# Attention row-maximum path: computing the negated maxima and sending them to the query stack become two steps, and the sends move to another DMA queue

A Trainium2 kernel in raw Bass, reviewed for correctness before it was run.

## The reference

~~~python
import numpy as np
import jax
import jax.numpy as jnp
def _softmax(x, axis=-1):
    return jax.nn.softmax(x, axis=axis)
def _gelu(x):
    return jax.nn.gelu(x, approximate=True)
def _silu(x):
    return jax.nn.silu(x)
def _sigmoid(x):
    return jax.nn.sigmoid(x)
def _layernorm(x, axis=-1, eps=1e-05):
    m = jnp.mean(x, axis=axis, keepdims=True)
    v = jnp.var(x, axis=axis, keepdims=True)
    return (x - m) / jnp.sqrt(v + eps)
def _scatter_add(tgt, idx, src, axis=0):
    return tgt.at[idx].add(src)
def _segment_sum(src, seg, n):
    return jax.ops.segment_sum(src, seg, n)
kernel_name = 'mk_xattn_ffn_d1_seqx_r4_8a5a5f'
def setup_inputs(seed: int=0):
    np.random.seed(seed)
    _w = jnp.asarray
    def _rec_inputs():
        import jax
        import jax.numpy as jnp
        _rk = jax.random.key(seed)
        x = -0.0002928 + 1 * jax.random.normal(jax.random.fold_in(_rk, 1), (8, 512, 256), jnp.float32)
        _lenS = 512 - jax.random.randint(jax.random.fold_in(_rk, 7), (8,), 0, max(1, 512 // 4) + 1, jnp.int32)
        _lenS2 = 512 - jax.random.randint(jax.random.fold_in(_rk, 8), (8,), 0, max(1, 512 // 4) + 1, jnp.int32)
        _ctx_1024P = jax.random.normal(jax.random.fold_in(_rk, 11), (8, 16, 256), jnp.float32)
        _ctx_1024c = jax.random.dirichlet(jax.random.fold_in(_rk, 511), 0.3 * jnp.ones((16,), jnp.float32), (8, 512))
        _ctx_1024t = jnp.einsum('bsk,bkd->bsd', _ctx_1024c, _ctx_1024P)
        _ctx_1024t = _ctx_1024t * jax.lax.rsqrt(jnp.mean(jnp.square(_ctx_1024t)) + 1e-12) * 0.953939
        ctx_1024 = -1.39393e-06 + 0.999914 * (_ctx_1024t + 0.3 * jax.random.normal(jax.random.fold_in(_rk, 611), (8, 512, 256), jnp.float32))
        return (x, ctx_1024)
    x, ctx_1024 = _rec_inputs()
    def _L0_xattn_setup():
        import jax, jax.numpy as jnp
        import numpy as np
        EPS_BACKEND = 1e-06
        NORM_EPS = 1e-06
        NUM_HEADS = 4
        def _mlstm_forward(q, k, v, ig_kernel, ig_bias, fg_kernel, fg_bias, outnorm_weight):
            B, S, E = q.shape
            NH = ig_bias.shape[0]
            DH = E // NH
            gate_input = jnp.concatenate([q, k, v], axis=-1)
            igate = gate_input @ ig_kernel + ig_bias
            fgate = gate_input @ fg_kernel + fg_bias
            qh = q.reshape(B, S, NH, DH).transpose(0, 2, 1, 3)
            kh = k.reshape(B, S, NH, DH).transpose(0, 2, 1, 3)
            vh = v.reshape(B, S, NH, DH).transpose(0, 2, 1, 3)
            ig = igate.transpose(0, 2, 1)
            fg = fgate.transpose(0, 2, 1)
            log_fg = jax.nn.log_sigmoid(fg)
            cums = jnp.concatenate([jnp.zeros((B, NH, 1), log_fg.dtype), jnp.cumsum(log_fg, axis=-1)], axis=-1)
            fg_mat = cums[..., :, None] - cums[..., None, :]
            mask = jnp.tril(jnp.ones((S + 1, S + 1), bool))
            fg_mat = jnp.where(mask, fg_mat, -jnp.inf)[..., 1:, 1:]
            log_D = fg_mat + ig[..., None, :]
            max_log_D = jnp.max(log_D, axis=-1, keepdims=True)
            D = jnp.exp(log_D - max_log_D)
            qk = jnp.einsum('bnsd,bntd->bnst', qh, kh) / jnp.sqrt(jnp.float32(DH))
            C = qk * D
            normalizer = jnp.maximum(jnp.abs(C.sum(-1, keepdims=True)), jnp.exp(-max_log_D))
            h = jnp.einsum('bnst,bntd->bnsd', C / (normalizer + EPS_BACKEND), vh)
            h = h.transpose(0, 2, 1, 3)
            mean = h.mean(-1, keepdims=True)
            var = h.var(-1, keepdims=True)
            hn = (h - mean) * jax.lax.rsqrt(var + NORM_EPS) * outnorm_weight
            return hn.reshape(B, S, E)
        key = jax.random.key(seed)
        ks = jax.random.split(key, 8)
        B, S, E, NH = (2, 512, 256, NUM_HEADS)
        DH = E // NH
        q = jax.random.normal(ks[0], (B, S, E), jnp.float32)
        k = jax.random.normal(ks[1], (B, S, E), jnp.float32)
        v = jax.random.normal(ks[2], (B, S, E), jnp.float32)
        ig_kernel = jax.random.normal(ks[3], (3 * E, NH), jnp.float32) * 0.02
        fg_kernel = jax.random.normal(ks[4], (3 * E, NH), jnp.float32) * 0.02
        ig_bias = jax.random.normal(ks[5], (NH,), jnp.float32) * 0.1
        fg_bias = jnp.linspace(3.0, 6.0, NH, dtype=jnp.float32)
        outnorm_weight = jnp.ones((NH, DH), jnp.float32)
        return {'q': q, 'k': k, 'v': v, 'ig_kernel': ig_kernel, 'ig_bias': ig_bias, 'fg_kernel': fg_kernel, 'fg_bias': fg_bias, 'outnorm_weight': outnorm_weight}
    _L0_xattn_all = _L0_xattn_setup()
    _L0_xattn_in = {k: v for k, v in _L0_xattn_all.items() if k in ('ig_kernel', 'ig_bias', 'fg_kernel', 'fg_bias', 'outnorm_weight')}
    del _L0_xattn_all
    def _L0_ffn_setup():
        import jax, jax.numpy as jnp
        import numpy as np
        B, S, D, H, M, E, K = (4, 256, 256, 16, 2, 8, 2)
        KD = D // H
        F = 2 * D
        EPS = 1e-06
        def _ln(x, g, b):
            m = jnp.mean(x, axis=-1, keepdims=True)
            v = jnp.mean(jnp.square(x - m), axis=-1, keepdims=True)
            return (x - m) * jax.lax.rsqrt(v + EPS) * g + b
        key = jax.random.key(seed)
        ks = jax.random.split(key, 12)
        r = lambda i, shape: jax.random.normal(ks[i], shape, jnp.float32) * 0.02
        return {'x': jax.random.normal(ks[0], (B, S, D), jnp.float32), 'ln1_g': jnp.ones((D,), jnp.float32), 'ln1_b': jnp.zeros((D,), jnp.float32), 'ln2_g': jnp.ones((D,), jnp.float32), 'ln2_b': jnp.zeros((D,), jnp.float32), 'mha_wq': r(1, (M, D, H, KD)), 'mha_bq': jnp.zeros((M, H, KD), jnp.float32), 'mha_wk': r(2, (M, D, H, KD)), 'mha_bk': jnp.zeros((M, H, KD), jnp.float32), 'mha_wv': r(3, (M, D, H, KD)), 'mha_bv': jnp.zeros((M, H, KD), jnp.float32), 'mha_wo': r(4, (M, H, KD, D)), 'mha_bo': jnp.zeros((M, D), jnp.float32), 'mha_rw': r(5, (D, M)), 'mha_rb': jnp.zeros((M,), jnp.float32), 'ffn_rw': r(6, (D, E)), 'ffn_rb': jnp.zeros((E,), jnp.float32), 'fw1': r(7, (E, D, F)), 'fw2': r(8, (E, F, D))}
    _L0_ffn_all = _L0_ffn_setup()
    _L0_ffn_in = {k: v for k, v in _L0_ffn_all.items() if k in ('ln1_g', 'ln1_b', 'ln2_g', 'ln2_b', 'mha_wq', 'mha_bq', 'mha_wk', 'mha_bk', 'mha_wv', 'mha_bv', 'mha_wo', 'mha_bo', 'mha_rw', 'mha_rb', 'ffn_rw', 'ffn_rb', 'fw1', 'fw2')}
    del _L0_ffn_all
    return {'x': x, 'ctx_1024': ctx_1024, 'L0_xattn_ig_kernel': _L0_xattn_in['ig_kernel'], 'L0_xattn_ig_bias': _L0_xattn_in['ig_bias'], 'L0_xattn_fg_kernel': _L0_xattn_in['fg_kernel'], 'L0_xattn_fg_bias': _L0_xattn_in['fg_bias'], 'L0_xattn_outnorm_weight': _L0_xattn_in['outnorm_weight'], 'L0_ffn_ln1_g': _L0_ffn_in['ln1_g'], 'L0_ffn_ln1_b': _L0_ffn_in['ln1_b'], 'L0_ffn_ln2_g': _L0_ffn_in['ln2_g'], 'L0_ffn_ln2_b': _L0_ffn_in['ln2_b'], 'L0_ffn_mha_wq': _L0_ffn_in['mha_wq'], 'L0_ffn_mha_bq': _L0_ffn_in['mha_bq'], 'L0_ffn_mha_wk': _L0_ffn_in['mha_wk'], 'L0_ffn_mha_bk': _L0_ffn_in['mha_bk'], 'L0_ffn_mha_wv': _L0_ffn_in['mha_wv'], 'L0_ffn_mha_bv': _L0_ffn_in['mha_bv'], 'L0_ffn_mha_wo': _L0_ffn_in['mha_wo'], 'L0_ffn_mha_bo': _L0_ffn_in['mha_bo'], 'L0_ffn_mha_rw': _L0_ffn_in['mha_rw'], 'L0_ffn_mha_rb': _L0_ffn_in['mha_rb'], 'L0_ffn_ffn_rw': _L0_ffn_in['ffn_rw'], 'L0_ffn_ffn_rb': _L0_ffn_in['ffn_rb'], 'L0_ffn_fw1': _L0_ffn_in['fw1'], 'L0_ffn_fw2': _L0_ffn_in['fw2']}
def reference(x, ctx_1024, L0_xattn_ig_kernel, L0_xattn_ig_bias, L0_xattn_fg_kernel, L0_xattn_fg_bias, L0_xattn_outnorm_weight, L0_ffn_ln1_g, L0_ffn_ln1_b, L0_ffn_ln2_g, L0_ffn_ln2_b, L0_ffn_mha_wq, L0_ffn_mha_bq, L0_ffn_mha_wk, L0_ffn_mha_bk, L0_ffn_mha_wv, L0_ffn_mha_bv, L0_ffn_mha_wo, L0_ffn_mha_bo, L0_ffn_mha_rw, L0_ffn_mha_rb, L0_ffn_ffn_rw, L0_ffn_ffn_rb, L0_ffn_fw1, L0_ffn_fw2):
    import jax
    import jax.numpy as jnp
    def _L0_xattn_ref(q, k, v, ig_kernel, ig_bias, fg_kernel, fg_bias, outnorm_weight):
        import jax, jax.numpy as jnp
        import numpy as np
        EPS_BACKEND = 1e-06
        NORM_EPS = 1e-06
        NUM_HEADS = 4
        def _mlstm_forward(q, k, v, ig_kernel, ig_bias, fg_kernel, fg_bias, outnorm_weight):
            B, S, E = q.shape
            NH = ig_bias.shape[0]
            DH = E // NH
            gate_input = jnp.concatenate([q, k, v], axis=-1)
            igate = gate_input @ ig_kernel + ig_bias
            fgate = gate_input @ fg_kernel + fg_bias
            qh = q.reshape(B, S, NH, DH).transpose(0, 2, 1, 3)
            kh = k.reshape(B, S, NH, DH).transpose(0, 2, 1, 3)
            vh = v.reshape(B, S, NH, DH).transpose(0, 2, 1, 3)
            ig = igate.transpose(0, 2, 1)
            fg = fgate.transpose(0, 2, 1)
            log_fg = jax.nn.log_sigmoid(fg)
            cums = jnp.concatenate([jnp.zeros((B, NH, 1), log_fg.dtype), jnp.cumsum(log_fg, axis=-1)], axis=-1)
            fg_mat = cums[..., :, None] - cums[..., None, :]
            mask = jnp.tril(jnp.ones((S + 1, S + 1), bool))
            fg_mat = jnp.where(mask, fg_mat, -jnp.inf)[..., 1:, 1:]
            log_D = fg_mat + ig[..., None, :]
            max_log_D = jnp.max(log_D, axis=-1, keepdims=True)
            D = jnp.exp(log_D - max_log_D)
            qk = jnp.einsum('bnsd,bntd->bnst', qh, kh) / jnp.sqrt(jnp.float32(DH))
            C = qk * D
            normalizer = jnp.maximum(jnp.abs(C.sum(-1, keepdims=True)), jnp.exp(-max_log_D))
            h = jnp.einsum('bnst,bntd->bnsd', C / (normalizer + EPS_BACKEND), vh)
            h = h.transpose(0, 2, 1, 3)
            mean = h.mean(-1, keepdims=True)
            var = h.var(-1, keepdims=True)
            hn = (h - mean) * jax.lax.rsqrt(var + NORM_EPS) * outnorm_weight
            return hn.reshape(B, S, E)
        return _mlstm_forward(q, k, v, ig_kernel, ig_bias, fg_kernel, fg_bias, outnorm_weight)
    def _L0_ffn_ref(x, ln1_g, ln1_b, ln2_g, ln2_b, mha_wq, mha_bq, mha_wk, mha_bk, mha_wv, mha_bv, mha_wo, mha_bo, mha_rw, mha_rb, ffn_rw, ffn_rb, fw1, fw2):
        import jax, jax.numpy as jnp
        import numpy as np
        B, S, D, H, M, E, K = (4, 256, 256, 16, 2, 8, 2)
        KD = D // H
        F = 2 * D
        EPS = 1e-06
        def _ln(x, g, b):
            m = jnp.mean(x, axis=-1, keepdims=True)
            v = jnp.mean(jnp.square(x - m), axis=-1, keepdims=True)
            return (x - m) * jax.lax.rsqrt(v + EPS) * g + b
        n1 = _ln(x, ln1_g, ln1_b)
        mha_probs = jax.nn.softmax(jnp.mean(n1, axis=1) @ mha_rw + mha_rb, axis=-1)
        q = jnp.einsum('btd,mdhk->mbhtk', n1, mha_wq) + mha_bq[:, None, :, None, :]
        kk = jnp.einsum('btd,mdhk->mbhtk', n1, mha_wk) + mha_bk[:, None, :, None, :]
        v = jnp.einsum('btd,mdhk->mbhtk', n1, mha_wv) + mha_bv[:, None, :, None, :]
        scores = jnp.einsum('mbhtk,mbhsk->mbhts', q, kk) / jnp.sqrt(jnp.float32(KD))
        attn = jax.nn.softmax(scores, axis=-1)
        ctx = jnp.einsum('mbhts,mbhsk->mbthk', attn, v)
        mha_out = jnp.einsum('mbthk,mhkd->mbtd', ctx, mha_wo) + mha_bo[:, None, None, :]
        x = x + jnp.einsum('mbtd,bm->btd', mha_out, mha_probs)
        n2 = _ln(x, ln2_g, ln2_b)
        ffn_probs = jax.nn.softmax(jnp.mean(n2, axis=1) @ ffn_rw + ffn_rb, axis=-1)
        topk_p, topk_i = jax.lax.top_k(ffn_probs, K)
        topk_p = topk_p / jnp.sum(topk_p, axis=-1, keepdims=True)
        sw1 = fw1[topk_i]
        sw2 = fw2[topk_i]
        h = jax.nn.gelu(jnp.einsum('btd,bkdf->bktf', n2, sw1), approximate=False)
        eo = jnp.einsum('bktf,bkfd->bktd', h, sw2)
        return x + jnp.einsum('bktd,bk->btd', eo, topk_p)
    x = x + _L0_xattn_ref(_layernorm(x, axis=-1), ctx_1024, ctx_1024, L0_xattn_ig_kernel, L0_xattn_ig_bias, L0_xattn_fg_kernel, L0_xattn_fg_bias, L0_xattn_outnorm_weight)
    x = x + _L0_ffn_ref(_layernorm(x, axis=-1), L0_ffn_ln1_g, L0_ffn_ln1_b, L0_ffn_ln2_g, L0_ffn_ln2_b, L0_ffn_mha_wq, L0_ffn_mha_bq, L0_ffn_mha_wk, L0_ffn_mha_bk, L0_ffn_mha_wv, L0_ffn_mha_bv, L0_ffn_mha_wo, L0_ffn_mha_bo, L0_ffn_mha_rw, L0_ffn_mha_rb, L0_ffn_ffn_rw, L0_ffn_ffn_rb, L0_ffn_fw1, L0_ffn_fw2)
    return x
_drawn_inputs = setup_inputs
def setup_inputs(seed=0):
    import zlib
    import numpy as np
    out = dict(_drawn_inputs(seed))
    spreads = {'L0_xattn_outnorm_weight': (1.0, 0.2),
     'L0_ffn_ln1_g': (1.0, 0.6),
     'L0_ffn_ln1_b': (0.0, 0.739),
     'L0_ffn_ln2_g': (1.0, 0.6),
     'L0_ffn_ln2_b': (0.0, 1.674),
     'L0_ffn_mha_bq': (0.0, 0.8),
     'L0_ffn_mha_bk': (0.0, 2.0),
     'L0_ffn_mha_bv': (0.0, 0.591),
     'L0_ffn_mha_bo': (0.0, 0.525),
     'L0_ffn_mha_rb': (0.0, 2.0),
     'L0_ffn_ffn_rb': (0.0, 0.763)}
    factors = {'L0_xattn_ig_bias': 64.0,
     'L0_ffn_mha_wq': 8.0,
     'L0_ffn_mha_wk': 8.0,
     'L0_ffn_mha_wv': 8.0,
     'L0_ffn_mha_wo': 4.731,
     'L0_ffn_mha_rw': 8.0,
     'L0_ffn_ffn_rw': 4.834,
     'L0_ffn_fw1': 2.711}
    for name, (base, spread) in spreads.items():
        noise = np.random.default_rng([zlib.crc32(name.encode()), seed]).standard_normal(out[name].shape)
        drawn = base * np.exp(spread * noise) if base else spread * noise
        out[name] = jnp.asarray(drawn.astype(out[name].dtype))
    for name, factor in factors.items():
        out[name] = (out[name] * factor).astype(out[name].dtype)
    return out
~~~

## The kernel before

This version passed the check below.

Parts that the change does not touch are left out, as marked.

~~~python
from contextlib import ExitStack
import numpy as np
import concourse.bass as bass
from concourse import mybir
F32 = mybir.dt.float32
BF16 = mybir.dt.bfloat16
U32 = mybir.dt.uint32
ALU = mybir.AluOpType
ACT = mybir.ActivationFunctionType
AX = mybir.AxisListType.X
P = 128
ENGINES = ("pe", "act", "dve", "pool", "sp")
class Point:
    def __init__(self, sem_name, region, count, unit):
        self.sem_name, self.region, self.count, self.unit = sem_name, region, count, unit
class Queues:
    def __init__(self):
        self.items = {e: {} for e in ENGINES}
        self.counts = {}
        self.region = None
    def enter(self, region):
        self.region = region
# ... lines 23 to 26 left out
    def put(self, engine, fn, *waits):
        point = self._point(engine, 1)
        self.items[engine].setdefault(self.region, []).append((fn, [w for w in waits if w is not None], point))
        return point
    def dma(self, engine, stream, fn, *waits):
        point = self._point(stream, 16)
        self.items[engine].setdefault(self.region, []).append((fn, [w for w in waits if w is not None], point))
# ... lines 34 to 36 left out
class Stage:
    def __init__(self, pieces, pause):
        self.pieces, self.pause, self.left, self.over = pieces, pause, 0, False
    def tick(self):
        if self.left == 0 and not self.over:
            try:
                self.left = next(self.pieces) or self.pause
# ... lines 44 to 63 left out
def build(nc, d, out):
    B, S, E = d["x"].shape
    NT = S // P
    KC = E // P
    NH = d["ig_bias"].shape[0]
    DH = E // NH
    NG = NH * NT
    M, _, H, KD = d["wq"].shape
    HC = P // KD
    NX = d["ffn_rb"].shape[0]
    FF = d["fw1"].shape[2]
    FC = FF // P
    TOPK = 2
    QUAD = 4
    NQ = M * H // QUAD
    TERMS_K = (0, 0, 1, 1, 0, 2)
    TERMS_Q = (0, 1, 0, 1, 2, 0)
    KROWS = len(TERMS_K) * KD
    VW = KD + 1
    q = Queues()
    ctx = ExitStack()
    with ctx:
        def sb(name, shape, dt=F32):
            return ctx.enter_context(nc.sbuf_tensor(name, shape, dt))
        psum = ctx.enter_context(nc.psum_tensor("psum", [P, 8, 512], F32))
# ... lines 89 to 125 left out
        AW = NH * (DH + 1)
# ... lines 127 to 141 left out
        kst = sb("kst", [P, M * H, S], BF16)
        qst = sb("qst", [P, M * H, S], BF16)
        vst = sb("vst", [P, NT, M * H, VW])
        mpc = sb("mpc", [P, M])
        mx = sb("mx", [P, M * H, NT])
        mrow = sb("mrow", [QUAD * NT, 2, 2, P], BF16)
        prob = sb("prob", [P, 2, QUAD, S])
        ctxs = sb("ctxs", [P, S])
        rden = sb("rden", [P, NT, QUAD])
        cx = sb("cx", [P, NT, M, H * KD])
        x2k = sb("x2k", [P, NT, E])
# ... lines 153 to 174 left out
        parts_dram = nc.dram_tensor("parts_dram", (2, M, KC, 3, P, S), BF16, kind="Internal").ap()
        def sem(name):
            return ctx.enter_context(nc.semaphore(name))
        q.enter("setup")
        def load(stream, dst, src):
            return q.dma("sp", stream, lambda e, b: e.dma_start(dst, src, allow_slow_non_contiguous=True))
        ldk0 = load("first_ctx", kin[:], d["ctx_1024"][0].rearrange("(t p) n -> p t n", p=P))
        ldx0 = load("first_x", xin[:], d["x"][0].rearrange("(t p) n -> p t n", p=P))
# ... lines 183 to 209 left out
        consts = q.put("pool", lambda e, b: e.memset(vst[:, :, :, KD:KD + 1], 1.0))
        q.put("dve", lambda e, b: e.memset(kst[KROWS:KROWS + 2, :, :], 1.0))
        q.put("dve", lambda e, b: e.memset(psum[:, 6, :], 0.0))
        for h in range(NH):
# ... lines 214 to 219 left out
        def tr(out_, in_, n, *waits):
            return q.put("pe", lambda e, b: e.transpose(out_, in_, ident[0:n, 0:n]), *waits)
        def act(out_, in_, f, *waits, **kw):
            return q.put("act", lambda e, b: e.activation(out_, in_, f, **kw), *waits)
        def tt(eng, out_, a, c, op, *waits):
            return q.put(eng, lambda e, b: e.tensor_tensor(out_, a, c, op), *waits)
# ... lines 226 to 262 left out
        def softmax(sc, v, p1):
            p2 = red(sc.sm[:, 0:1], v[:], ALU.max, p1)
            p3 = ts("dve", v[:], v[:], sc.sm[:, 0:1], None, ALU.subtract, None, p2)
            p4 = act(v[:], v[:], ACT.Exp, p3)
            p5 = red(sc.sm[:, 1:2], v[:], ALU.add, p4)
            p6 = q.put("dve", lambda e, b: e.reciprocal(sc.sm[:, 2:3], sc.sm[:, 1:2]), p5)
            return ts("dve", v[:], v[:], sc.sm[:, 2:3], None, ALU.mult, None, p6)
        def stage_a(ahead, late, x_free, n1T_free, stack_free, vst_free, result):
            ldk = ldk0 if ahead == 0 else q.dma("sp", "load_ctx", lambda e, b: e.dma_start(
                kin[:], d["ctx_1024"][bass.ds(b + ahead, 1)].rearrange("o (t p) n -> p (o t) n", p=P)))
            vcopy = copy("pool", vaug[:, :, :, 0:DH], kin[:].rearrange("p t (h d) -> p t h d", h=NH), ldk)
            yield
            kTd = []
            for c in range(KC):
                kTd.append(chunk_to_columns(kin, c, lambda c, ps, w: act(kT[:, c, :], ps, ACT.Copy, w), ldk))
                yield
            while x_free and not x_free[0]:
                yield
            ldx = ldx0 if ahead == 0 else q.dma("sp", "load_x", lambda e, b: e.dma_start(
                xin[:], d["x"][bass.ds(b + ahead, 1)].rearrange("o (t p) n -> p (o t) n", p=P)), *(x_free or ()))
            yield 5
# ... lines 284 to 292 left out
            for c in range(KC):
                qTd.append(chunk_to_columns(qn, c, lambda c, ps, w: act(qT[:, c, :], ps, ACT.Copy, w), qdone))
                yield
            gates = []
            for g in range(2):
# ... lines 298 to 300 left out
                for c in range(KC):
                    last = mm(psum[0:NH, bk_, :], wgate[:, c, g, :], qT[:, c, :], False, c == KC - 1, *qTd)
                gates.append(act((gi, gf)[g], psum[0:NH, bk_, :], ACT.Identity, last, bias=gbias[:, g:g + 1]))
                ring.free(bk_, gates[-1])
                yield
            igd, fgd = gates
            a1 = act(ga, gf, ACT.Abs, fgd)
            a2 = act(ga, ga, ACT.Exp, a1, scale=-1.0)
            a3 = act(ga, ga, ACT.Ln, a2, bias=onecol[0:NH, :])
            yield
            lfd = stt(lf, gf, 0.0, ga, ALU.min, ALU.subtract, a3)
# ... lines 312 to 327 left out
            for h in range(NH):
# ... lines 329 to 331 left out
                for c in range(NT):
                    last = act(cmat[:, h, c * P:(c + 1) * P], psum[:, bg, c * P:(c + 1) * P], ACT.Exp, w, cold,
                               gends[-1], bias=cols[:, 0, c, h:h + 1], scale=-1.0)
                ring.free(bg, last)
# ... lines 336 to 345 left out
            yield
            act(dec[:, 0, 1:NT, :], dec[:, 0, 1:NT, :], ACT.Exp, dd)
            act(dec[:, 1, 0:NT - 1, :], dec[:, 1, 0:NT - 1, :], ACT.Exp)
            act(dec[:, 2, 1:NT - 1, :], dec[:, 2, 1:NT - 1, :], ACT.Exp)
            decd = act(dec[:, 3, :, :], dec[:, 3, :, :], ACT.Exp)
            wsc = ts("dve", dec[:, 1, 0:NT - 1, :], dec[:, 1, 0:NT - 1, :], DH ** -0.5, None, ALU.mult, None, decd)
            vw = tt("pool", vdec, vaug[:, 0:NT - 1],
# ... lines 353 to 414 left out
            numf = num.rearrange("p c h n -> p (c h) n")
            n_ = act(nrm[:, 1, :], numf[:, :, DH], ACT.Abs, *numd)
            n0 = tt("dve", nrm[:, 0, :], nrm[:, 1, :], dec[:, 3].rearrange("p c h -> p (c h)"), ALU.max, n_, decd)
            n1_ = ts("dve", nrm[:, 0, :], nrm[:, 0, :], 1e-6, None, ALU.add, None, n0)
# ... lines 419 to 426 left out
            yield 2
            sq = act(hs, hh, ACT.Square, hc)
            yield 2
            v1 = red(hm[:, 1, :], hs, ALU.add, sq)
            v2 = ts("dve", hm[:, 2, :], hm[:, 1, :], 1.0 / DH, 1e-6, ALU.mult, ALU.add, v1)
            v3 = power(hm[:, 3, :], hm[:, 2, :], NG, v2)
            hv = hh.rearrange("p (c h) n -> p c (h n)", c=NT)
            hw = tt("pool", hs.rearrange("p (c h) n -> p c (h n)", c=NT), hv,
                    onw[:].unsqueeze(1).to_broadcast([P, NT, E]), ALU.mult, v1, *late)
            yield
            yield
            hn = tt("dve", hh, hs, over_head(hm[:, 3, :]), ALU.mult, v3, hw)
            yield
            x2d = tt("pool", xin[:], xin[:], hv, ALU.add, hn)
            yield
            yield
            mo = moments(sa, xin, x2d)
            r0 = ts("dve", sa.rstd[:, 0, :], sa.mv[:, :, 1], 1e-5, None, ALU.add, None, mo)
            r1 = power(sa.rstd[:, 1, :], sa.rstd[:, 0, :], NT, r0)
            yield 3
            r2 = tt("dve", sa.rstd[:, 2, :], sa.mv[:, :, 1], sa.rstd[:, 1, :], ALU.mult, r1)
            r3 = tt("dve", sa.rstd[:, 2, :], sa.rstd[:, 2, :], sa.rstd[:, 1, :], ALU.mult, r2)
            r4 = ts("dve", sa.rstd[:, 2, :], sa.rstd[:, 2, :], 1e-6, None, ALU.add, None, r3)
            r5 = power(sa.rstd[:, 3, :], sa.rstd[:, 2, :], NT, r4)
            r6 = tt("pool", sa.rstd[:, 3, :], sa.rstd[:, 3, :], sa.rstd[:, 1, :], ALU.mult, r5)
            yield 3
            for t in range(NT):
                n1d = ts("dve", qn[:, t, :], xin[:, t, :], sa.mv[:, t, 0:1], sa.rstd[:, 3, t:t + 1],
                         ALU.subtract, ALU.mult, r6)
            yield
            n1Td = []
            for c in range(KC):
                n1Td.append(chunk_to_columns(qn, c, lambda c, ps, w: act(
                    n1T[:, c, :], ps, ACT.Identity, w, *n1T_free, *late, scale=ln1[:, 0, c:c + 1], bias=ln1[:, 1, c:c + 1],
                    accum_out=sa.msum[:, c:c + 1]), n1d))
                yield
            if late:
                n1Td.append(ts("dve", bqs[:], bq[:], KD ** -0.5, None, ALU.mult, None, *late))
            slot_free = [None, None]
            n = 0
            for m in range(M):
                for which, (w_, bias_, scale_) in enumerate(((wk, bk, 1.0), (wq, bqs, KD ** -0.5))):
                    sts = []
                    for c in range(KC):
                        sl = n % 2
                        n += 1
                        bp, free = ring.take()
                        for kc in range(KC):
                            w = mm(psum[:, bp, :], w_[:, kc, m, c * P:(c + 1) * P], n1T[:, kc, :], kc == 0, kc == KC - 1,
                                   *n1Td, *late, *free)
                        f1 = act(proj[:, sl, :], psum[:, bp, :], ACT.Identity, w, slot_free[sl], bias=bias_[:, m, c:c + 1],
                                 scale=scale_)
                        f2 = act(parts[:, sl, 0, :], psum[:, bp, :], ACT.Identity, w, slot_free[sl],
                                 bias=bias_[:, m, c:c + 1], scale=scale_)
                        ring.free(bp, f2)
                        yield 1
                        g2 = tt("dve", resid[:, sl, :], proj[:, sl, :], parts[:, sl, 0, :], ALU.subtract, f1, f2)
                        g3 = copy("dve", parts[:, sl, 1, :], resid[:, sl, :], g2)
                        g4 = tt("dve", parts[:, sl, 2, :], resid[:, sl, :], parts[:, sl, 1, :], ALU.subtract, g3)
                        slot_free[sl] = q.dma("sp", f"store_{sl}", lambda e, b, m=m, c=c, sl=sl, which=which: e.dma_start(
                            parts_dram[which, m, c].rearrange("j p s -> p j s"), parts[:, sl, :, :]), g4)
                        sts.append(slot_free[sl])
                        yield 1
                    if m == 0:
                        while stack_free and not stack_free[0]:
                            yield
                        result[which] = load_stack(which, 0, *sts, *(stack_free or ()))
                if m == 0:
                    while vst_free and not vst_free[0]:
                        yield
                    for pt in range(NT // 2):
                        project_v(0, pt, *n1Td, *(vst_free or ()))
                        yield
                    bcd = mean_columns(sa, *n1Td)
                    yield
                    p1 = logits(sa, mp, rw, rb, M, bcd)
                    softmax(sa, mp, p1)
                    yield
        def load_stack(which, m, *waits):
            for i, j in enumerate((TERMS_K, TERMS_Q)[which]):
                for c in range(KC):
                    ld = q.dma("sp", f"stack_{which}_{m}", lambda e, b, c=c, i=i, j=j: e.dma_start(
                        (kst, qst)[which][i * KD:(i + 1) * KD, m * H + c * HC:m * H + (c + 1) * HC, :],
                        parts_dram[which, m, c, j].rearrange("(h k) s -> k h s", k=KD)), *waits)
            return ld
        def project_v(m, pt, *waits):
            bvb, free = ring.take()
            for i in range(2):
                t = 2 * pt + i
                for kc in range(KC):
                    w = mm(psum[:, bvb, i * H * KD:(i + 1) * H * KD], n1T[:, kc, t * P:(t + 1) * P], wv[:, kc, m, :],
                           kc == 0, kc == KC - 1, *waits, *free)
            v_ = psum[:, bvb, :].rearrange("p (t h k) -> p t h k", t=2, k=KD)
            for i in range(2):
                vd = tt("dve", vst[:, 2 * pt + i, m * H:(m + 1) * H, 0:KD], v_[:, i],
                        bv[:, m].rearrange("p (h k) -> p h k", k=KD), ALU.add, w)
            ring.free(bvb, vd)
            return w, vd
        def stage_c(behind, points):
            for t in range(NT):
                xfd = ts("dve", x3[:, t, :], x2k[:, t, :], mk[:, 0, t:t + 1], mk[:, 1, t:t + 1], ALU.subtract, ALU.mult)
            x3a = tt("pool", x3[:], x3[:], bmix[:].unsqueeze(1).to_broadcast([P, NT, E]), ALU.add, xfd)
            points["bmix_read"] = x3a
            cxTd = []
            for m in range(M):
                for c in range(KC):
                    cxTd.append(chunk_to_columns(cx[:, :, m, :], c, lambda c, ps, w, m=m: act(
                        cxT[:, m, c, :], ps, ACT.Copy, w)))
            points["cx_read"] = cxTd[-1]
            yield
            for t in range(NT):
                bw, free = ring.take()
                k = 0
                for m in range(M):
                    for c in range(KC):
                        w = mm(psum[:, bw, 0:E], cxT[:, m, c, t * P:(t + 1) * P], wo[:, m, c, :], k == 0,
                               k == M * KC - 1, *cxTd, *free)
                        k += 1
                x3d = tt("dve", x3[:, t, :], x3[:, t, :], psum[:, bw, 0:E], ALU.add, w, x3a)
                ring.free(bw, x3d)
                yield 2
            wo_read = w
            accd = tt("dve", acc[:], x3[:], x2k[:], ALU.add, x3d)
            points["x2k_read"] = accd
            mo = moments(se, x3, x3d)
            r0 = ts("dve", se.rstd[:, 0, :], se.mv[:, :, 1], 1e-6, None, ALU.add, None, mo)
            r1 = power(se.rstd[:, 1, :], se.rstd[:, 0, :], NT, r0)
            yield
            for t in range(NT):
                n2d = ts("dve", x3[:, t, :], x3[:, t, :], se.mv[:, t, 0:1], se.rstd[:, 1, t:t + 1],
                         ALU.subtract, ALU.mult, r1, accd)
            yield
            n2Td = []
            for c in range(KC):
                n2Td.append(chunk_to_columns(x3, c, lambda c, ps, w: act(
                    n2T[:, c, :], ps, ACT.Identity, w, scale=ln2[:, 0, c:c + 1], bias=ln2[:, 1, c:c + 1],
                    accum_out=se.msum[:, c:c + 1]), n2d))
                yield
            bcd = mean_columns(se, *n2Td)
            yield
            p1 = logits(se, ep, fr, fb, NX, bcd)
            p4 = softmax(se, ep, p1)
            yield
            p5 = q.put("dve", lambda e, b: e.max(top[:], ep[:]), p4)
            topd = q.put("dve", lambda e, b: e.max_index(topi[:], top[:], ep[:]), p5)
            p6 = red(se.sm[:, 3:4], top[:, 0:TOPK], ALU.add, p5)
            p7 = q.put("dve", lambda e, b: e.reciprocal(se.sm[:, 3:4], se.sm[:, 3:4]), p6)
            gated = ts("dve", gate[:], top[:, 0:TOPK], se.sm[:, 3:4], None, ALU.mult, None, p7)
            yield 6
            def fetch(k, tag, dst, src, *waits):
                def fn(e, b):
                    x_ = e.value_load(topi[0:1, k:k + 1], min_val=0, max_val=NX - 1)
                    return e.dma_start(dst[:], src[bass.ds(x_, 1)].rearrange("o (c p) n -> p (o c) n", p=P))
                return q.dma("sp", f"expert_{tag}", fn, topd, *waits)
            w1d = fetch(0, "w1", w1, d["fw1"], *n2Td)
            w2d = fetch(0, "w2", w2, d["fw2"])
            yield 8
            hfree = (wo_read,)
            for k in range(TOPK):
                hd_ = []
                for f in range(FC):
                    bh, free = ring.take()
                    for kc in range(KC):
                        w = mm(psum[:, bh, :], w1[:, kc, f * P:(f + 1) * P], n2T[:, kc, :], kc == 0, kc == KC - 1,
                               w1d, *n2Td, *free)
                    hd_.append(act(hT[:, f, :], psum[:, bh, :], ACT.Gelu, w, *hfree))
                    ring.free(bh, hd_[-1])
                    if f + 1 < FC:
                        yield 2
                if k + 1 < TOPK:
                    w1d = fetch(k + 1, "w1", w1, d["fw1"], w)
                yield
                for t in range(NT):
                    be, free = ring.take()
                    for f in range(FC):
                        w = mm(psum[:, be, 0:E], hT[:, f, t * P:(t + 1) * P], w2[:, f, :], f == 0, f == FC - 1,
                               *hd_, w2d, *free)
                    yield 1
                    accd = stt(acc[:, t, :], psum[:, be, 0:E], gate[:, k:k + 1], acc[:, t, :], ALU.mult, ALU.add,
                               w, gated, accd)
                    ring.free(be, accd)
                    yield 2
                hfree = (w,)
                if k + 1 < TOPK:
                    w2d = fetch(k + 1, "w2", w2, d["fw2"], w)
            points["out"] = q.dma("sp", "store_out", lambda e, b: e.dma_start(
                out[bass.ds(b - behind, 1)].rearrange("o (t p) n -> p (o t) n", p=P), acc[:]), accd)
        class Attention:
            def __init__(self):
                self.sc_free, self.sm_free = [(), ()], [(), ()]
                self.cx_free, self.pr_free, self.cs_free, self.rd_free = (), [(), ()], (), ()
                self.mrow_free = [(), ()]
                self.tile_n = self.sm_n = 0
                self.mxd, self.rowd, self.expd, self.scored = {}, {}, {}, {}
            def maximum(self, qq, j, t, *waits):
                h = qq % NQ * QUAD + j
                i = self.sm_n % 2
                self.sm_n += 1
                w = mm(psum[:, 2 + i, :], qst[0:KROWS, h, t * P:(t + 1) * P], kst[0:KROWS, h, :], True, True,
                       *waits, *self.sm_free[i])
                r = red(mx[:, h, t:t + 1], psum[:, 2 + i, :], ALU.max, w)
                self.sm_free[i] = (r,)
                self.mxd[qq] = r
            def max_rows(self, qq, *waits):
                n = qq % NQ
                bk_, free = ring.take()
                src = psum[0:QUAD * NT, bk_, 0:P]
                w = tr(src, mx[:, n * QUAD:(n + 1) * QUAD, :].rearrange("p h t -> p (h t)"), P, self.mxd[qq], *free)
                i = qq % 2
                a = ts("dve", mrow[:, i, 0, :], src, -1.0, None, ALU.mult, None, w, *self.mrow_free[i])
                c_ = stt(mrow[:, i, 1, :], src, -1.0, mrow[:, i, 0, :], ALU.mult, ALU.subtract, a)
                ring.free(bk_, c_)
                for r in range(2):
                    ld = q.dma("sp", f"rows_{i}", lambda e, b, r=r: e.dma_start(
                        qst[KROWS + r:KROWS + r + 1, n * QUAD:(n + 1) * QUAD, :], mrow[:, i, r, :]), c_, *waits)
                self.mrow_free[i] = (ld,)
                self.rowd[qq] = ld
            def score(self, qq, g, j):
                sl = g % 2
                i = self.tile_n % 2
                self.tile_n += 1
                h = qq * QUAD + j
                w = mm(psum[:, i, :], kst[0:KROWS + 2, h, g * P:(g + 1) * P], qst[0:KROWS + 2, h, :],
                       True, True, self.rowd.get(qq), *self.sc_free[i])
                x_ = act(prob[:, sl, j, :], psum[:, i, :], ACT.Exp, w, *self.pr_free[sl])
                self.sc_free[i] = (x_,)
                self.expd[(qq, g)] = x_
                self.scored[qq] = w
            def values(self, qq, g, *waits):
                sl = g % 2
                for j in range(QUAD):
                    h = qq * QUAD + j
                    w = mm(psum[32 * j:32 * j + VW, 6, :], vst[:, g, h, :], prob[:, sl, j, :], g == 0, g == NT - 1,
                           self.expd[(qq, g)], *waits, *(self.cx_free if g == 0 else ()), tile_position=(0, 32 * j))
                self.pr_free[sl] = (w,)
                return w
            def copy_context(self, w):
                self.copied = act(ctxs[:], psum[:, 6, :], ACT.Copy, w, *self.cs_free)
                self.cx_free = (self.copied,)
            def context(self, qq, *waits):
                m = qq * QUAD // H
                bk_, free = ring.take()
                for t in range(NT):
                    w = tr(psum[:, bk_, t * P:(t + 1) * P], ctxs[:, t * P:(t + 1) * P], P, self.copied, *free)
                self.cs_free = (w,)
                v = psum[:, bk_, :].rearrange("p (t j n) -> p t j n", t=NT, j=QUAD)
                r = q.put("dve", lambda e, b: e.reciprocal(rden[:], v[:, :, :, KD]), w, *self.rd_free)
                o = (qq * QUAD) % H * KD
                c_ = stt(cx[:, :, m, o:o + QUAD * KD].rearrange("p t (j k) -> p t j k", k=KD), v[:, :, :, 0:KD],
                         mpc[:, m:m + 1], rden[:].unsqueeze(3).to_broadcast([P, NT, QUAD, KD]), ALU.mult, ALU.mult,
                         r, *waits)
                self.rd_free = (c_,)
                ring.free(bk_, c_)
        def finish(*points):
            q.put("sp", lambda e, b: e.nop(), *points)
        LEAD = 3
        def region(name, with_c, with_a):
            q.enter(name)
            ring.reset()
            at = Attention()
            points, result = {}, {}
            x_free, stack_free, vst_free, n1T_free = [], [], [], []
            mpd = copy("dve", mpc[:], mp[:])
            output = Stage(stage_c(1, points) if with_c else iter(()), 4)
            def carry():
                c1 = act(x2k[:], xin[:], ACT.Copy, points.get("x2k_read"))
                copy("pool", mk[:, 0, :], sa.mv[:, :, 0], points.get("x2k_read"))
                c2 = copy("pool", mk[:, 1, :], sa.rstd[:, 1, :])
                b0 = ts("dve", bmix[:], bo[:, 0, :], mpc[:, 0:1], None, ALU.mult, None, mpd, points.get("bmix_read"))
                stt(bmix[:], bo[:, 1, :], mpc[:, 1:2], bmix[:], ALU.mult, ALU.add, b0)
                return c1, c2
            def second_values():
                for pt in range(NT // 2):
                    w, points["v1"] = project_v(1, pt)
                    yield
                n1T_free.append(w)
            a_waits = {"x": [], "stack": [], "vst": [], "n1T": n1T_free}
            values2 = Stage(second_values(), 4)
            inputs = Stage(stage_a(1, (), a_waits["x"], n1T_free, a_waits["stack"], a_waits["vst"], result)
                           if with_a else iter(()), 2)
            inputs.tick()
            s1 = [load_stack(which, 1) for which in range(2)]
            carried = False
            if with_a:
                a_waits["x"].append(None)
                a_waits["stack"].append(None)
                a_waits["vst"].append(None)
            if with_c:
                output.tick()
                output.left = 1
            tile = 0
            for qq in range(NQ):
                for g in range(NT):
                    slot = qq * NT + g
                    for j in range(QUAD):
                        at.score(qq, g, j)
                        for _ in range(2 if slot < LEAD and j % 2 == 0 else 1):
                            if tile < (NQ - 1) * QUAD * NT:
                                ahead = 1 + tile // (QUAD * NT)
                                at.maximum(ahead, tile // NT % QUAD, tile % NT, *(s1 if ahead >= NQ // 2 else ()))
                                tile += 1
                        if qq == NQ - 1 and with_a:
                            at.maximum(NQ, g, j, result[0], result[1])
                        values2.tick()
                        output.tick()
                        if not carried and (not with_c or "x2k_read" in points):
                            carried = True
                            c2 = carry()
                            if with_a:
                                a_waits["x"][:] = c2
                        inputs.tick()
                        for w_ in (0, 1):
                            if w_ in result and ("p", w_) not in result:
                                result["p", w_] = 1
                                print(name, "stack", w_, "slot", slot, j)
                        if inputs.over and "o" not in result:
                            result["o"] = 1
                            print(name, "over", slot, j)
                        if output.over and "c" not in result:
                            result["c"] = 1
                            print(name, "c over", slot, j)
                    if g > 0:
                        at.values(qq, g - 1, *((points["v1"],) if qq >= NQ // 2 else ()))
                    elif qq > 0:
                        w = at.values(qq - 1, NT - 1)
                        at.copy_context(w)
                    if g == 1 and qq > 0:
                        at.context(qq - 1, points.get("cx_read"), mpd)
                    if g == LEAD - 1 and qq + 1 < NQ:
                        at.max_rows(qq + 1)
                    if with_a and slot == NQ // 2 * NT:
                        a_waits["stack"][0] = at.scored[NQ // 2 - 1]
                        a_waits["vst"][0] = w
                if qq == NQ - 2 and with_a:
                    while inputs.tick() and (0 not in result or 1 not in result):
                        inputs.left = 0
                    print("forced", name)
            w = at.values(NQ - 1, NT - 1, points["v1"])
            at.copy_context(w)
            if with_a:
                at.max_rows(NQ, a_waits["stack"][0])
            at.context(NQ - 1, points.get("cx_read"), mpd)
            output.rest()
            inputs.rest()
            finish(points.get("out"), *at.mrow_free[0], *at.mrow_free[1], *s1,
                   *(Point(f"store_{i}", name, q.total(f"store_{i}", name), 16) for i in range(2) if with_a))
        q.enter("start")
        result = {}
        for _ in stage_a(0, (weights,), [], [], [], [], result):
            pass
        at = Attention()
        for j in range(QUAD):
            for t in range(NT):
                at.maximum(0, j, t, result[0], result[1])
        at.max_rows(0)
        finish(*at.mrow_free[0], *(Point(f"store_{i}", "start", q.total(f"store_{i}", "start"), 16) for i in range(2)))
        region("first", False, True)
        region("middle", True, True)
        region("last", True, False)
        q.enter("tail")
        ring.reset()
        points = {}
        for _ in stage_c(0, points):
            pass
        finish(points["out"])
        q.region = "setup"
        q.put("sp", lambda e, b: e.nop())
        q.put("pe", lambda e, b: e.transpose(psum[:, 0, 0:P], ident[:], ident[:]), consts)
        q.put("act", lambda e, b: e.activation(gate[:, 0:1], onecol[:], ACT.Copy), consts)
        streams = sorted({s for s, _ in q.counts})
        sems = {s: sem("s_" + s) for s in streams}
        block = ctx.enter_context(nc.Block())
        order = [("setup", 1), ("start", 1), ("first", 1), ("middle", B - 2), ("last", 1), ("tail", 1)]
        def run(engine):
            def issue(e, name, b, base, in_loop):
                seen = {}
                for other in ENGINES if name != "setup" else ():
                    e.wait_ge(sems[other], base(other))
                    e.nop(nofuse=True)
                for fn, waits, point in q.items[engine].get(name, []):
                    new = False
                    for w in waits:
                        if seen.get((w.sem_name, w.region), 0) >= w.count:
                            continue
                        assert w.region in (name, "setup")
                        seen[(w.sem_name, w.region)] = w.count
                        new = True
                        e.wait_ge(sems[w.sem_name], w.count + (base(w.sem_name) if w.region == name else 0))
                        if in_loop and engine == "sp":
                            e.nop(nofuse=True)
                    if in_loop and new and engine != "sp":
                        e.nop(nofuse=True)
                    ins = fn(e, b)
                    ins.then_inc(sems[point.sem_name], point.unit)
            def body(e):
                done = {s: 0 for s in streams}
                batch = 0
                for name, times in order:
                    if times == 1:
                        issue(e, name, batch, lambda s: done[s], False)
                    else:
                        with e.Fori(0, times) as i:
                            held = {}
                            def base(s, i=i, held=held):
                                if s not in held:
                                    held[s] = e.snap(i * q.total(s, name) + done[s])
                                return held[s]
                            issue(e, name, i + batch, base, True)
                    for s in streams:
                        done[s] += times * q.total(s, name)
                    if name in ("first", "middle"):
                        batch += times
            return body
        block.sync(run("sp"))
        block.gpsimd(run("pool"))
        block.scalar(run("act"))
        block.vector(run("dve"))
        block.tensor(run("pe"))
_SHORT = {"x": "x", "ctx_1024": "ctx_1024"}
_PREFIXES = ("L0_xattn_", "L0_ffn_mha_", "L0_ffn_")
def _short(name):
    for p in _PREFIXES:
        if name.startswith(p):
            return name[len(p):]
    return name
def kernel(**inputs):
    import concourse.bacc as _bacc
    from concourse.bass_utils import run_bass_kernel_spmd as _run
    nc = _bacc.Bacc("TRN2", target_bir_lowering=False, num_devices=1)
    arrays, d = {}, {}
    for name in inputs:
        a = np.ascontiguousarray(inputs[name])
        arrays[f"in_{name}"] = a
        d[_short(name)] = nc.dram_tensor(f"in_{name}", a.shape, mybir.dt.from_np(a.dtype), kind="ExternalInput").ap()
    shape = inputs["x"].shape
    out = nc.dram_tensor("out", shape, F32, kind="ExternalOutput").ap()
    build(nc, d, out)
    r = _run(nc, [arrays], core_ids=[0])
    return r.results[0]["out"]
~~~

## The change

The negated row maxima of the next head group are still computed in `max_rows`, but their two small DMAs into `qst` rows `KROWS` and `KROWS + 1` move into a new `send_rows`. The DMAs are issued from the Activation queue, so they no longer queue behind the stack, store and expert traffic on SP. Inside a region's group loop the send is placed one key tile after the maxima are formed. By then the vector work should be done, and the Activation queue should hardly wait for it.

~~~diff
--- before.py
+++ after.py
@@ -626,20 +626,24 @@
                        *waits, *self.sm_free[i])
                 r = red(mx[:, h, t:t + 1], psum[:, 2 + i, :], ALU.max, w)
                 self.sm_free[i] = (r,)
                 self.mxd[qq] = r
-            def max_rows(self, qq, *waits):
+            def max_rows(self, qq):
                 n = qq % NQ
                 bk_, free = ring.take()
                 src = psum[0:QUAD * NT, bk_, 0:P]
                 w = tr(src, mx[:, n * QUAD:(n + 1) * QUAD, :].rearrange("p h t -> p (h t)"), P, self.mxd[qq], *free)
                 i = qq % 2
                 a = ts("dve", mrow[:, i, 0, :], src, -1.0, None, ALU.mult, None, w, *self.mrow_free[i])
                 c_ = stt(mrow[:, i, 1, :], src, -1.0, mrow[:, i, 0, :], ALU.mult, ALU.subtract, a)
                 ring.free(bk_, c_)
+                self.mrow_done = c_
+            def send_rows(self, qq, *waits):
+                n, i = qq % NQ, qq % 2
                 for r in range(2):
-                    ld = q.dma("sp", f"rows_{i}", lambda e, b, r=r: e.dma_start(
-                        qst[KROWS + r:KROWS + r + 1, n * QUAD:(n + 1) * QUAD, :], mrow[:, i, r, :]), c_, *waits)
+                    ld = q.dma("act", f"rows_{i}", lambda e, b, r=r: e.dma_start(
+                        qst[KROWS + r:KROWS + r + 1, n * QUAD:(n + 1) * QUAD, :], mrow[:, i, r, :]),
+                        self.mrow_done, *waits)
                 self.mrow_free[i] = (ld,)
                 self.rowd[qq] = ld
             def score(self, qq, g, j):
                 sl = g % 2
@@ -726,8 +730,10 @@
                                 at.maximum(ahead, tile // NT % QUAD, tile % NT, *(s1 if ahead >= NQ // 2 else ()))
                                 tile += 1
                         if qq == NQ - 1 and with_a:
                             at.maximum(NQ, g, j, result[0], result[1])
+                        if g == LEAD and j == 0 and qq + 1 < NQ:
+                            at.send_rows(qq + 1)
                         values2.tick()
                         output.tick()
                         if not carried and (not with_c or "x2k_read" in points):
                             carried = True
@@ -763,9 +769,10 @@
                     print("forced", name)
             w = at.values(NQ - 1, NT - 1, points["v1"])
             at.copy_context(w)
             if with_a:
-                at.max_rows(NQ, a_waits["stack"][0])
+                at.max_rows(NQ)
+                at.send_rows(NQ, a_waits["stack"][0])
             at.context(NQ - 1, points.get("cx_read"), mpd)
             output.rest()
             inputs.rest()
             finish(points.get("out"), *at.mrow_free[0], *at.mrow_free[1], *s1,
@@ -778,8 +785,9 @@
         for j in range(QUAD):
             for t in range(NT):
                 at.maximum(0, j, t, result[0], result[1])
         at.max_rows(0)
+        at.send_rows(0)
         finish(*at.mrow_free[0], *(Point(f"store_{i}", "start", q.total(f"store_{i}", "start"), 16) for i in range(2)))
         region("first", False, True)
         region("middle", True, True)
         region("last", True, False)
~~~

## The check

The check is the build for the chip, then a run in the instruction-level simulator with its race detector on. The run must end, and the outputs must be finite and agree with the reference within bounds. The ways it can end:

A. it passes
B. a data race: two accesses to the same memory (SBUF, PSUM or DRAM) that nothing orders, a PSUM bank conflict among them
C. a semaphore race: a wait that different increments can meet, or an increment or clear that is not ordered with a wait and can change what the wait sees
D. deadlock or hang: instructions wait on each other for ever, whether the build finds the cycle, the simulator stops, or the run times out
E. NaN or inf turns up in an output or on the way
F. wrong values: finite, but they differ from the reference by more than the check allows
G. a read of memory that was never written or still holds another tile's data, or an access out of bounds
H. the build refuses the kernel: no space, an operand or instruction that the hardware rules do not allow, or a check of the builder such as low-precision accumulation
I. the chip stops the program with an error

## The review, before the run

**Source buffer `mrow`.** DVE writes slot `qq % 2` in `max_rows`, and the DMA in `send_rows` reads it.
- Read after write: the DMA waits on `self.mrow_done`, which is `c_`, the second of the two DVE writes. `c_` itself waits on `a`.
- `max_rows(qq + 1)` runs at g = 2 and `send_rows(qq + 1)` at g = 3, j = 0. No other `max_rows` falls between, so the single field is not overwritten.
- Write after read: `a` waits on `*self.mrow_free[i]`, now set in `send_rows`. The next use of a slot is two groups later, after that assignment. For `max_rows(NQ)`, NQ = 2·16/4 = 8, the slot is 0 and its last send was for group 6.

**Destination `qst` rows 96 and 97.** KROWS = 6·16 = 96, and `load_stack` writes only rows 0 to 95.
- Groups 1 to 7 were last read by `score` in the previous region. ACT starts every region with `e.wait_ge(sems[other], base(other))` plus a nop for every engine, PE included.
- Group 0 is rewritten at the region's end while its scores belong to the same region. `send_rows(NQ, a_waits["stack"][0])` keeps that wait. ACT may drop it through `seen`, having already waited for that PE point before an exp.
- A wait made for an ACTIVATE might not hold back a DMA, but the order also comes through `c_`. `c_` follows the PE transpose, which is issued after those scores.
- Read after write: `score` waits on `self.rowd.get(qq)`. NT = 4, so g = LEAD = 3 exists, and `rowd[qq + 1]` is set before `score(qq + 1, 0, 0)` is queued. Group 0 relies on `finish` and the region barrier.

**Elided waits on ACT.** This deserves the least trust, because ACT now mixes engine instructions and DMAs.
- Between `c_` and the send, ACT queues only the exp of `score(qq, 3, 0)`, whose waits are on PE. `maximum` adds only PE and DVE work.
- ACT therefore cannot have seen `c_` already, and the DVE wait is emitted for the DMA itself. In the loop a nop follows it, as for a single wait on SP.
- The second DMA (r = 1) directly follows the first in the same stream.

**Semaphores.** All `rows_i` increments now come from ACT, 32 per send.
- "start" gives `rows_0` 32. "first" and each "middle" trip give 128 to each (groups 1, 3, 5, 7 and 2, 4, 6, 8). "last" gives 96 and 128.
- These counts go through the same `_point`, and `base` uses the same totals.
- A later send on one semaphore follows its own `c_`. Before that, DVE has waited for the full earlier count through `mrow_free`, so an early increment cannot satisfy an older wait. `finish` waits for the last count of both streams.

**Deadlock.** Every wait names a point already put, and every engine keeps put order. ACT waiting on `c_` depends on the PE transpose, on DVE maxima and on ring frees, all queued earlier. No cycle can form.

**What SP loses.** SP no longer waits on `c_`, so other SP transfers could have leaned on it.
- `load_stack(which, 0)` waits on its stores and on `stack_free`. `load_x` waits on both carry copies. Stores to `parts_dram` wait on `g4`, the output store on `accd`, and expert fetches on `topd`.
- Stores to `parts_dram[which, 1]` must follow the `s1` reads. PE maxima for groups 4 and up wait on `s1`, DVE reductions follow them, and the m = 1 `g4` is later on DVE. That chain never used the rows DMA.
- `seen` on SP only loses entries, so more waits are emitted there.

**Build and numerics.** ACT may issue plain hardware-generated DMAs; the Trainium skill's "DMA: Bandwidth & Descriptors" names SP and ACT as that pair. Shapes are unchanged: 16×128 into 1×4×512, bf16 to bf16, with no cast. `n`, `i` and `r` are bound per call. No dynamic address or extra register is needed, and arithmetic is untouched.

Chances: A 90%, B 4%, C 1%, D 2%, E 0.5%, F 1%, G 0.5%, H 1%, I 0%.

Forecast: A

## The result

The version passed the check.

## Which parts matter

Each of these was run through the same check:

- the change without its part at lines 630 to 630 (from `def max_rows(self, qq, *waits):`) of the kernel before: passed the check

## Why

The change moves two DMAs to another issuing queue and, inside the group loop, into the next key tile. It passes because every ordering they relied on is carried by a semaphore wait that the code still emits.

**Reading `mrow` after DVE wrote it.** `send_rows` passes `self.mrow_done`, which is `c_`, the second of the two DVE writes. `c_` waits on `a`. With LEAD = 3, `max_rows(qq + 1)` is queued at the end of g = 2 and the send at g = 3, j = 0. ACT queues only one exp in between, and that waits on PE, so `seen` cannot already hold `c_` and the DVE wait is emitted. Passing `a` instead of `c_` would leave row r = 1 unordered against its write.

**Overwriting `mrow`.** `a` still waits on `*self.mrow_free[i]`. That field is now set in `send_rows`, two groups before the slot is reused. If two `max_rows` calls came before one send, `self.mrow_done` would name the later group.

**Reading the rows in `score`.** PE waits on `self.rowd.get(qq)`. A missing entry gives `None`, and `put` drops it silently. NT = 4, so the branch `g == LEAD` is reached and the entry exists before group qq + 1 is scored. With LEAD = 4 the sends inside the group loop would never be queued and nothing would complain at that point. Leaving out `send_rows(0)` in "start" would leave group 0's two rows without their write there.

**Rewriting group 0 at the region's end.** ACT's last exp has already waited for a later PE point than `a_waits["stack"][0]`, so that wait is dropped by `seen`. Order comes through `c_`: it follows the PE transpose, queued after every score of the region. Groups 1 to 7 are protected by the wait on all five engines at each region's start.

**Counts on `rows_i`.** Each send adds 32 from two DMAs, and `ld` is the second, so consumers wait for the full sum. By the Trainium skill's "DMA: Bandwidth & Descriptors", a hardware-queue DMA on k engines posts 16 − k increments at once. The slowest dimensions as written are 4 and 16, which by its rule gives k = 4 if the instruction carries them so. A wait for only the first DMA's 16 could then be met by 12 + 12 early increments. Within a region, a later send on the same semaphore follows a `c_` whose `a` waited for the earlier total; across regions, `finish` waits for the last count of both streams.

**Deadlock.** ACT now also waits for DVE's `c_` in the middle of its stream. Every point it waits for was put earlier, and each engine keeps put order, so no cycle can form.

The run with line 630 left as it was also passed. That shows only that the unused `*waits` parameter does not matter, since all three calls of `max_rows` pass none. No run isolates the move to ACT, the later placement or the split. All the slips above are not run, and no timing is shown, so whether the move saves time is open.

## On a chip

No chip run is shown. The waits on `rows_i` rest on full completion counts, which the skill's DMA page says mean that all data has landed, the other waits on increments attached to the producing instructions, and the waits at a region's start also on SP's `nop` in `finish`, which comes behind SP's own waits for the DMA counts, so the ordering argument should carry over. Whether ACT stalls on `c_` at chip timing, and what that costs the exps behind it, is not settled by a simulator pass.

## The review in hindsight

The forecast was right. The deciding step was "ACT therefore cannot have seen `c_` already, and the DVE wait is emitted for the DMA itself": it listed what ACT queues between `max_rows` and the send, instead of assuming that the listed wait reaches the machine. Following group 0's rewrite past a wait that `seen` may drop, and finding the order again through `c_` and the transpose, closed the other real suspicion.

Two points could be firmer. The review says ACT "may drop" the `stack` wait; the last exps of the region wait on later PE points, so it does drop it. On semaphores it shows why an early increment of a later send cannot meet an older wait, but it does not say why the two DMAs of one send can share a semaphore: `ld` is overwritten in the loop, so only the second point is ever waited on.

## What to carry to other kernels

When a DMA moves to another issuing engine, recheck the waits that are really emitted there: a wait listed in the call can be dropped because that engine has already waited for something later. When one function is split in two, check that fields passed between the halves are set before every reader is queued, above all where a missing entry is accepted silently. Where several DMAs share one semaphore, consumers should wait for the full sum, because single increments may arrive before the data; check also that no later DMA on that semaphore can be issued before that sum is reached.
